# A change to a kernel

A Trainium2 kernel in raw Bass. Each change is traced through the code before it is run; then its result is given, and at the end why.

## The inputs

From the reference program:

~~~python
kernel_name = 'mk_gps_d1_gnn_r8_bff6d9'
~~~

The reference program's inputs, by name, type and shape:

~~~text
x: float32 [384, 1024]
src: int32 [12288]
dst: int32 [12288]
edge_type_5: int32 [12288]
L0_gnn_edge_type_weights: float32 [4]
L0_gnn_wq: float32 [1024, 1024]
L0_gnn_bq: float32 [1024]
L0_gnn_wk: float32 [1024, 1024]
L0_gnn_bk: float32 [1024]
L0_gnn_wv: float32 [1024, 1024]
L0_gnn_bv: float32 [1024]
L0_gnn_wiq: float32 [1024, 1024]
L0_gnn_biq: float32 [1024]
L0_gnn_wik: float32 [1024, 1024]
L0_gnn_bik: float32 [1024]
L0_gnn_wiv: float32 [1024, 1024]
L0_gnn_biv: float32 [1024]
L0_gnn_wo: float32 [1024, 1024]
L0_gnn_bo: float32 [1024]
L0_mix_Wq: float32 [1024, 1024]
L0_mix_bq: float32 [1024]
L0_mix_Wk: float32 [1024, 1024]
L0_mix_bk: float32 [1024]
L0_mix_Wv: float32 [1024, 1024]
L0_mix_bv: float32 [1024]
L0_mix_Wo: float32 [1024, 1024]
L0_mix_bo: float32 [1024]
L0_ffn_base_W: float32 [1024, 1024]
L0_ffn_base_b: float32 [1024]
L0_ffn_disc_mu: float32 [8, 1024]
L0_ffn_disc_sigma: float32 [8, 1024]
L0_ffn_down_W: float32 [8, 1024, 64]
L0_ffn_down_b: float32 [8, 64]
L0_ffn_up_W: float32 [8, 64, 1024]
L0_ffn_up_b: float32 [8, 1024]
L0_ffn_conv_W: float32 [8, 1024, 1024]
L0_ffn_conv_b: float32 [8, 1024]
~~~

## The kernel

This version passes the check below. Parts that the changes do not touch are left out, as marked.

~~~python
from contextlib import ExitStack
import concourse.bass as bass
from concourse import mybir
F32 = mybir.dt.float32
F32R = mybir.dt.float32r
I32 = mybir.dt.int32
U32 = mybir.dt.uint32
ALU = mybir.AluOpType
ACT = mybir.ActivationFunctionType
X = mybir.AxisListType.X
ds = bass.ds
P = 128
N = 384
D = 1024
NT = N // P
KB = D // P
HD = 64
HALF = 512
E = 12288
CH = E // P
CJ = 3
STEPS = CH // CJ
STREAMS = 4
DEEP = CH // STREAMS
QUARTERS = (1, 2, 3, 0)
DEAD = 262144.0
EXPERTS = 8
R = 64
EPS = 1e-5
SCALE = 1.0 / HD ** 0.5
ABSENT = -1e30
SLOTS = 3
WARM = 21
FILL = 4
FIRST = 32
QUAD = 32
NQ = P // QUAD
JOBS = 40
SPARE = 4
A_SLOTS = (0, 1, 2, SLOTS + SPARE - 1)
A_USES = [(A_SLOTS[a % 4], a // 4) for a in range(FIRST)]
A_BANKS = (0, 1, 6, 7)
DEPTH = len(A_SLOTS) - 1
def slot_use(r):
    return r % SLOTS, FIRST // 4 + r // SLOTS
V2_JOBS = ((0, 1, 2, 3), (5, 6, 7, 8))
K2_FIRST = 4
def pair_jobs(j):
    first = 9 + 4 * j
    if j == KB - 1:
        return None, first + 1, first, first + 2
    return first, first + 1, first + 2, first + 3
TAIL = [slot_use(JOBS + b) for b in range(23)]
SPARE_FIRST = (0, 0, 0, FIRST // 4)
C_USES = TAIL[:16]
E_USES = [(SLOTS + n, SPARE_FIRST[n]) for n in range(SPARE)] + TAIL[16:20]
V_USES = [(SLOTS + n, SPARE_FIRST[n] + 1) for n in range(SPARE)] + TAIL[20:23] + [(SLOTS, 2)]
BIAS_ROW = 96
def score_bank(h, t):
    return 1 if h and t == NT - 1 else 2 + 3 * h + t
V2_BANKS = ((2, 3, 4), (5, 6, 7))
C_BANKS = ((3, 4, 6), (0, 5, 2))
E_BANKS = ((3, 2, 6), (0, 4, 5))
V_BANKS = (1, 7)
LN_BANKS = ((6, 4, 2), (6, 4, 0))
C_ID, C_TRI, C_ONES, C_EIDX, C_ONE, C_ALL = 0, 128, 256, 384, 392, 520
def gps_layer(nc, x, out, weights, conv, down, upT, up_b, down_b, conv_b, disc, bias_cols,
              rows, edge_weights, edge_rows, edge_cols, consts):
    with ExitStack() as ctx:
        def sb(name, shape, dt):
            return ctx.enter_context(nc.sbuf_tensor(name, shape, dt))
        def sem(name):
            return ctx.enter_context(nc.semaphore(name))
        key_dram = nc.dram_tensor("key_dram", [CH, P], F32, kind="Internal").ap()
        turn_dram = [nc.dram_tensor(f"turn{h}", [P, NT * N], F32, kind="Internal").ap() for h in range(2)]
        tables = [nc.dram_tensor(f"table{g}", [N * N, 1], F32, kind="Internal").ap() for g in range(STREAMS)]
# ... lines 77 to 86 left out
        U = sb("U", [P, 6 * D], F32)
        x_rows = U[:, 0:NT * D].rearrange("p (t d) -> p t d", t=NT)
# ... lines 89 to 105 left out
        cst = sb("cst", [P, C_ALL], F32)
# ... lines 107 to 133 left out
        PS = ctx.enter_context(nc.psum_tensor("PS", [P, 8, HALF], F32))
        raw += [V2[:].rearrange("p k n -> p (k n)")[:, n * D:(n + 1) * D] for n in range(3)]
        raw += [mask[:].rearrange("p t n -> p (t n)")[:, 0:D]]
        for part, k_tile, p_tile in ((w_hi, T1[0], probT[0]), (w_lo, T1[1], probT[1])):
# ... lines 138 to 140 left out
        k2f = U[:, NT * D:2 * NT * D]
        blank = Q2[:, 0:NT, :]
        bare = U[:, 4608:4608 + NT * P].rearrange("p (t n) -> p t n", t=NT)
        bias_rows = k2f[BIAS_ROW:BIAS_ROW + 2, 0:D]
        raw_down = k2f[:, D:D + KB * R].rearrange("p (k r) -> p k r", k=KB)
        raw_up = k2f[:, D + 512:D + 512 + KB * R].rearrange("p (k r) -> p k r", k=KB)
        raw_upb = k2f[:, 2 * D:2 * D + KB]
        raw_downb = k2f[:, 2 * D + 8:2 * D + 9]
        h_low = k2f[:, 2 * D + 16:2 * D + 16 + N]
        h_sum = k2f[:, 2 * D + 400:2 * D + 400 + N]
# ... lines 151 to 153 left out
        t0h = T0[0][:].rearrange("p k n -> p (k n)")
        t0l = T0[1][:].rearrange("p k n -> p (k n)")
        wd = t0h[:, 0:KB * P].rearrange("p (k m) -> p k m", k=KB)
        hT = [t0h[:, D:D + N], t0h[:, D + N:D + 2 * N]]
        aug = [t0l[:, c * D:(c + 1) * D].rearrange("p (k m) -> p k m", k=KB) for c in range(2)]
        pc = [T2[c][:].rearrange("p k n -> p (k n)")[:, 0:D] for c in range(2)]
        disc_in = sb("disc_in", [P, 2, EXPERTS, KB], F32)
# ... lines 161 to 251 left out
        small_in = sem("small_in")
        convb_in = sem("convb_in")
        down_hi = sem("down_hi")
        down_ready = sem("down_ready")
        aug_hi = sem("aug_hi")
        aug_ready = sem("aug_ready")
        aug_zero = sem("aug_zero")
        hdown_done = sem("hdown_done")
        hlow_ready = sem("hlow_ready")
        h_step = sem("h_step")
        hT_hi = sem("hT_hi")
        hT_ready = sem("hT_ready")
        pc_hi = sem("pc_hi")
        base_in = sem("base_in")
        pc_zero = sem("pc_zero")
        bias_hi = sem("bias_hi")
        bias_ready = sem("bias_ready")
        pc_ready = sem("pc_ready")
        y_done = sem("y_done")
        y_ready = sem("y_ready")
        stored = sem("stored")
        block = ctx.enter_context(nc.Block())
        @block.sync
        def _(sp):
            def load_weights(slot, use, src):
                sp.wait_ge(lo_ready[slot], use + 1)
                sp.dma_start(raw[slot][:], src).then_inc(w_in[slot], 16)
            for t in range(NT):
                sp.dma_start(x_rows[:, t, 0:HALF], x[t * P:(t + 1) * P, 0:HALF]).then_inc(x_in[t][0], 16)
            sp.wait_ge(x_in[1][0], 16)
            load_weights(*A_USES[0], weights[0])
            sp.wait_ge(x_in[2][0], 16)
            load_weights(*A_USES[1], weights[1])
            sp.dma_start(cst[:, C_TRI:C_ALL], consts[:, C_TRI:C_ALL]).then_inc(cst_in, 16)
            sp.dma_start(erow_i, edge_rows).then_inc(edges_in, 16)
            sp.dma_start(ecol_i, edge_cols).then_inc(edges_in, 16)
# ... lines 288 to 304 left out
            def blocks_out(j, h):
                sp.wait_ge(block_ready, j * 6 + 3 * h + 3)
                if j:
                    sp.wait_ge(turned_in[h], 64 * j)
                sp.dma_start(turn_dram[h], blocks).then_inc(block_out, 16)
            def turned_back(j, h):
                sp.wait_ge(block_out, 16 * (2 * j + h + 1))
                if h and j:
                    sp.wait_ge(pT_ready, 2 * j)
                for c in range(NQ):
                    sp.dma_start(landing[h][c * QUAD:(c + 1) * QUAD, :].rearrange("j (a y) -> j a y", a=NQ),
                                 turn_dram[h].rearrange("(a j) (c y) -> c j a y", a=NQ, c=NQ)[c]
                                 ).then_inc(turned_in[h], 16)
# ... lines 318 to 337 left out
            for e in range(4, 8):
                load_weights(*E_USES[e], weights[72 + 16 + e])
            sp.wait_ge(x2_turned, NT)
            sp.dma_start(bias_rows[0:1, :], rows[2:3, :]).then_inc(base_in, 16)
            sp.wait_ge(idx_ready, 1)
            expert = sp.value_load(pick_i[0:1, 0:1], min_val=0, max_val=EXPERTS - 1)
            sp.dma_start(raw_down, down[ds(expert, 1)].rearrange("a p k r -> (a p) k r")).then_inc(small_in, 16)
            sp.dma_start(raw_up, upT[ds(expert, 1)].rearrange("a p k r -> (a p) k r")).then_inc(small_in, 16)
            sp.dma_start(raw_upb, up_b[ds(expert, 1)].rearrange("a p k -> (a p) k")).then_inc(small_in, 16)
            sp.dma_start(raw_downb[0:R, :], down_b[ds(expert, 1)].rearrange("a r o -> (a r) o")).then_inc(small_in, 16)
            sp.dma_start(bias_rows[1:2, :], conv_b[ds(expert, 1)]).then_inc(convb_in, 16)
            for b, (s, use) in enumerate(V_USES):
                load_weights(s, use, conv[ds(expert * 8 + b, 1)].rearrange("a p n -> (a p) n"))
            for half in range(2):
                c = slice(half * HALF, (half + 1) * HALF)
                for t in range(NT):
                    sp.wait_ge(y_ready, half * NT + t + 1)
                    sp.dma_start(out[t * P:(t + 1) * P, c], x_rows[:, t, c]).then_inc(stored, 16)
            sp.wait_ge(stored, 16 * 2 * NT)
        @block.gpsimd
        def _(pool):
            def split_lo(slot, use):
                pool.wait_ge(hi_ready[slot], use + 1)
                pool.tensor_tensor(w_lo[slot][:], raw[slot][:], w_hi[slot][:].bitcast(F32),
                                   ALU.subtract).then_inc(lo_ready[slot], 1)
            pool.dma_start(ew[:], edge_weights.partition_broadcast(P)).then_inc(ew_in, 16)
            given = [(lo_ready[s], 1) for s in range(SLOTS + SPARE)] + [
                (w_used[s], 1) for s in range(SLOTS + SPARE)] + [
# ... lines 366 to 377 left out
            for k in range(CH):
# ... lines 379 to 381 left out
                pool.indirect_dma_start(
                    tables[g], bass.IndirectOffsetOnAxis(ap=where[:, k:k + 1], axis=0),
                    evalue[:, k:k + 1], None, bounds_check=N * N - 1,
                    oob_is_err=False).then_inc(scattered[g], 16)
            for g, into in enumerate([mask[:]] + later):
                pool.wait_ge(scattered[g], 16 * (DEEP + 1))
# ... lines 388 to 391 left out
            def mix_lo(j):
                pool.wait_ge(mh_ready, j + 1)
                pool.tensor_tensor(T2[1][:, j, :], mix_v, T2[0][:, j, :].bitcast(F32),
                                   ALU.subtract).then_inc(ml_ready, 1)
            def out_lo(j):
                pool.wait_ge(oh_ready, j + 1)
                high, low = (T0[c][:, j, :].rearrange("p (t a i) -> p a t i", t=NT, a=NQ) for c in range(2))
                pool.tensor_tensor(low, attn_o.rearrange("p (a t i) -> p a t i", t=NT, a=NQ), high.bitcast(F32),
                                   ALU.subtract).then_inc(ol_ready, 1)
            def values(j):
                mine = v2_rows[:, :, j * P:(j + 1) * P].rearrange("p t (h d) -> p t h d", h=2)
                pool.wait_ge(v_copied, 2 * NT)
                if j:
                    pool.wait_ge(pv_done, 2 * j)
                pool.tensor_copy(vs[:, :, :, 0:HD], mine).then_inc(vh_ready, 1)
                pool.wait_ge(vh_ready, j + 1)
                pool.tensor_tensor(vs[:, :, :, HD:P], mine, vs[:, :, :, 0:HD].bitcast(F32),
                                   ALU.subtract).then_inc(vs_ready, 1)
            for j in range(KB):
                if j:
# ... lines 412 to 419 left out
                if j == KB - 1:
                    pool.wait_ge(ql_ready, KB)
                    pool.dma_start(row_bo, rows[0:2, :].partition_broadcast(P)).then_inc(rows_in, 16)
            mix_lo(KB - 1)
            pool.wait_ge(ml_ready, KB)
            pool.wait_ge(pT_ready, KB * 2 - 1)
            pool.wait_ge(block_ready, KB * 6)
            pool.wait_ge(feat_ready, KB)
            pool.dma_start(x_rows, x.rearrange("(t p) d -> p t d", p=P)).then_inc(xr_in, 16)
            out_lo(KB - 1)
            pool.wait_ge(ol_ready, KB)
            pool.wait_ge(w_used[C_USES[15][0]], C_USES[15][1] + 2)
            pool.memset(t0l[:, 0:2 * D].bitcast(F32), 0.0).then_inc(aug_zero, 1)
            pool.wait_ge(aug_zero, 1)
            pool.memset(hT[0][R:P, :].bitcast(F32), 0.0).then_inc(aug_zero, 1)
            pool.wait_ge(aug_zero, 2)
            pool.memset(hT[1][R:P, :].bitcast(F32), 0.0).then_inc(aug_zero, 1)
            pool.wait_ge(aug_zero, 3)
            pool.memset(hT[0][R:R + 1, :].bitcast(F32), 1.0).then_inc(aug_zero, 1)
            pool.wait_ge(aug_zero, 4)
            pool.memset(hT[0][BIAS_ROW:BIAS_ROW + 2, :].bitcast(F32), 1.0).then_inc(aug_zero, 1)
            pool.wait_ge(aug_zero, 5)
            for part in range(2):
                pool.memset(pc[part][BIAS_ROW:P, :].bitcast(F32), 0.0).then_inc(pc_zero, 1)
                pool.wait_ge(pc_zero, part + 1)
            split_lo(*E_USES[7])
        @block.scalar
        def _(act):
            def split_hi(slot, use):
                act.wait_ge(w_in[slot], use * 16 + 16)
                act.wait_ge(w_used[slot], use + 1)
                act.activation(w_hi[slot][:], raw[slot][:], ACT.Copy).then_inc(hi_ready[slot], 1)
            def guess_rstd(n):
                t = n % NT
                act.wait_ge(var_ready, t + 3)
                act.activation(rstd[:, 1, t:t + 1], rstd[:, 0, t:t + 1], ACT.Sqrt).then_inc(rstd_guess, 1)
            def norm_rows(which, done):
                guess_rstd(NT * which)
                guess_rstd(NT * which + 1)
                act.wait_ge(rstd_ready, 2)
                act.activation(xn_rows[:, 1, :], x_rows[:, 1, :], ACT.Identity, scale=rstd[:, 2, 1:2],
                               bias=rstd[:, 3, 1:2]).then_inc(done, 1)
                guess_rstd(NT * which + 2)
            def turned(t, which=0):
                b = LN_BANKS[which][t]
                return PS[:, b:b + 2, :].rearrange("p b (k n) -> p (b k) n", k=4), slice(t * P, (t + 1) * P)
            for t in range(NT):
                act.dma_start(x_rows[:, t, HALF:D], x[t * P:(t + 1) * P, HALF:D]).then_inc(x_in[t][1], 16)
            act.dma_start(cst[:, 0:C_TRI], consts[:, 0:C_TRI]).then_inc(id_in, 16)
            act.wait_ge(warm_ready, 1)
            act.activation(tiny[:, 24:25], w_lo[2][:, 0:1].bitcast(F32), ACT.Sqrt)
# ... lines 471 to 477 left out
            for t in range(NT):
                act.wait_ge(xt_turned, t + 1)
                banks, r = turned(t)
                ks = slice(0, 4 if t == 2 else KB)
                act.activation(xT[0][:, ks, r], banks[:, ks, :], ACT.Copy).then_inc(xt_hi, 1)
                if t == 0:
                    split_hi(*A_USES[0])
# ... lines 485 to 492 left out
            for a in range(FIRST):
# ... lines 494 to 504 left out
                if a == KB:
                    act.wait_ge(cst_in, 16)
                    act.activation(head_ones[:], cst[:, C_ONES:C_ONES + P], ACT.Copy).then_inc(aprep, 1)
            def v2_out(half):
                slot, use = slot_use(V2_JOBS[half][3])
                for t in range(NT):
                    if half and t < NT - 1:
                        act.wait_ge(v_tile, t + 1)
                    else:
                        act.wait_ge(w_used[slot], use + 2)
                    act.activation(v2_rows[:, t, half * HALF:(half + 1) * HALF], PS[:, V2_BANKS[half][t], :],
                                   ACT.Copy).then_inc(v_copied, 1)
            def k2_hi(j, r):
                slot, use = slot_use(r)
                act.wait_ge(w_used[slot], use + 2)
                act.activation(k_part[0], PS[:, 0, 0:N], ACT.Identity,
                               bias=bias[:, 4 * KB + j:4 * KB + j + 1]).then_inc(kh_ready, 1)
            def q2_hi(j):
                if j:
                    act.wait_ge(score_done, 6 * j)
                act.activation(q_part[0][:], Q2[:, j, :], ACT.Copy).then_inc(qh_ready, 1)
# ... lines 526 to 537 left out
            def turned_hi(j, h):
                act.wait_ge(turned_in[h], 64 * (j + 1))
                act.wait_ge(pv_done, 2 * j + h)
                act.activation(probT[0][:].rearrange("p m (a x) -> p a m x", a=NQ),
                               landing[h].rearrange("p (a m x) -> p a m x", a=NQ, m=NT),
                               ACT.Copy).then_inc(pT_hi, 1)
# ... lines 544 to 547 left out
                def exps(h):
                    act.wait_ge(nmax_ready, j * 2 + (h + 1))
                    for t in range(NT):
                        act.activation(prob[:, h, t, :], prob[:, h, t, :], ACT.Exp, bias=nmax[:, h, t:t + 1],
                                       scale=SCALE, accum_out=ssum[:, h, t:t + 1]).then_inc(exp_done, 1)
                def normalise(h):
                    act.wait_ge(recip_done, j * 2 + (h + 1))
                    for t in range(NT):
                        act.activation(prob[:, h, t, :], prob[:, h, t, :], ACT.Copy,
                                       scale=rsum[:, h, t:t + 1]).then_inc(prob_ready, 1)
                def square(dst, bank, n, r):
                    slot, use = slot_use(r)
                    act.wait_ge(w_used[slot], use + 2)
                    act.activation(dst, PS[:, bank, 0:N], ACT.Square,
                                   bias=bias[:, n * KB + j:n * KB + j + 1]).then_inc(sq_done, 1)
# ... lines 563 to 595 left out
            def mix_value(j, rv):
                slot, use = slot_use(rv)
                act.wait_ge(w_used[slot], use + 2)
                if j:
                    act.wait_ge(ml_ready, j)
                act.activation(mix_v, PS[:, 1, 0:N], ACT.Identity,
                               bias=bias[:, 8 * KB + j:8 * KB + j + 1]).then_inc(mixv_ready, 1)
            def pv_copy(j, h):
                act.wait_ge(pv_done, j * 2 + (h + 1))
                if j and h == 0:
                    act.wait_ge(ol_ready, j)
                rows_in_psum = slice(64 * (1 - h), 64 * (1 - h) + 64)
                act.activation(attn_o[64 * h:64 * h + 64, :], PS[rows_in_psum, 7, 0:N],
                               ACT.Copy).then_inc(pv_copied, 1)
            def mix_hi(j):
                act.wait_ge(mix_ready, j + 2)
                act.activation(T2[0][:, j, :], mix_v, ACT.Copy).then_inc(mh_ready, 1)
            def out_hi(j):
                act.wait_ge(o_summed, j * 2 + 3)
                act.activation(T0[0][:, j, :].rearrange("p (t a i) -> p a t i", t=NT, a=NQ),
                               attn_o.rearrange("p (a t i) -> p a t i", t=NT, a=NQ), ACT.Copy).then_inc(oh_ready, 1)
            for j in range(KB):
                pair(j)
# ... lines 619 to 626 left out
            def x2_high(t):
                act.wait_ge(x2_turned, t + 1)
                banks, r = turned(t, 1)
                act.activation(xT[0][:, :, r], banks, ACT.Copy).then_inc(x2_hi, 1)
            def x2_copy(t):
                act.wait_ge(x2_done, t + 1)
                banks, r = turned(t, 1)
                act.activation(xn_T[:, :, r], banks, ACT.Copy).then_inc(x2_copied, 1)
            act.wait_ge(pv_done, 2 * KB)
            for b in range(5, 16):
# ... lines 637 to 659 left out
                act.activation(sq_junk_act, xn_T[:, k, :], ACT.Square,
                               accum_out=moments[:, 1, k:k + 1]).then_inc(moment_sq, 1)
            split_hi(*E_USES[7])
            for b in range(5):
                split_hi(*V_USES[b])
            act.wait_ge(hdown_done, 1)
            act.activation(h_low[0:R, :], PS[R:2 * R, 7, 0:N], ACT.Copy).then_inc(hlow_ready, 1)
            split_hi(*V_USES[5])
            act.wait_ge(h_step, 2)
            act.activation(hT[0][0:R, :], h_sum[0:R, :], ACT.Copy).then_inc(hT_hi, 1)
            split_hi(*V_USES[6])
            split_hi(*V_USES[7])
            for half in range(2):
                slot, use = V_USES[4 * half + 3]
                act.wait_ge(w_used[slot], use + 2)
                act.activation(pc[0][0:BIAS_ROW, half * HALF:(half + 1) * HALF], PS[0:BIAS_ROW, V_BANKS[half], :],
                               ACT.Copy).then_inc(pc_hi, 1)
        @block.vector
        def _(dve):
            normed = [0]
            def step(ins):
                normed[0] += 1
                ins.then_inc(norm_step, 1)
                dve.wait_ge(norm_step, normed[0])
            def half_stats(t, c):
                dve.bn_stats(stats[:, t, c, :], x_rows[:, t, c * HALF:(c + 1) * HALF]).then_inc(norm_step, 1)
                normed[0] += 1
            def row_stats(t):
                dve.wait_ge(norm_step, normed[0])
                step(dve.bn_aggr(mv[:, t, :], stats[:, t, :, :].rearrange("p c s -> p (c s)")))
                dve.tensor_scalar(rstd[:, 0, t:t + 1], mv[:, t, 1:2], EPS, None, ALU.add).then_inc(var_ready, 1)
            def row_norm(which, t, done):
                v, y, z, m = (rstd[:, c, t:t + 1] for c in range(4))
                dve.wait_ge(rstd_guess, t + 3)
# ... lines 694 to 700 left out
                if which or t != 1:
                    dve.tensor_scalar(xn_rows[:, t, :], x_rows[:, t, :], mv[:, t, 0:1], z,
                                      ALU.subtract, ALU.mult).then_inc(done, 1)
            def turned(t, which=0):
                b = LN_BANKS[which][t]
                return PS[:, b:b + 2, :].rearrange("p b (k n) -> p (b k) n", k=4), slice(t * P, (t + 1) * P)
            dve.memset(w_lo[2][:, 0:P + HALF].bitcast(F32), 0.0).then_inc(warm_ready, 1)
            def first_stats(t):
                for c in range(2):
                    dve.wait_ge(x_in[t][c], 16)
                    half_stats(t, c)
            def first_var(ts):
                dve.wait_ge(norm_step, normed[0])
                for t in ts:
                    dve.bn_aggr(mv[:, t, :], stats[:, t, :, :].rearrange("p c s -> p (c s)")).then_inc(norm_step, 1)
                normed[0] += len(ts)
                dve.wait_ge(norm_step, normed[0])
                c = slice(ts[0], ts[-1] + 1)
                dve.tensor_scalar(rstd[:, 0, c], mv[:, c, 1], EPS, None, ALU.add).then_inc(var_ready, 1)
            def first_roots(ts, guess):
                c = slice(ts[0], ts[-1] + 1)
                v, y, z = (rstd[:, n, c] for n in range(3))
                dve.wait_ge(rstd_guess, guess)
                step(dve.reciprocal(y, y))
                step(dve.tensor_tensor(z, y, v, ALU.mult))
                step(dve.scalar_tensor_tensor(out=z, in0=z, scalar=-0.5, in1=y, op0=ALU.mult, op1=ALU.mult))
                step(dve.scalar_tensor_tensor(out=z, in0=z, scalar=1.5, in1=y, op0=ALU.add, op1=ALU.mult))
# ... lines 728 to 736 left out
            for t in (1, 2):
                dve.tensor_scalar(xn_rows[:, t, :], x_rows[:, t, :], mv[:, t, 0:1], rstd[:, 2, t:t + 1],
                                  ALU.subtract, ALU.mult).then_inc(xn_ready, 1)
            def split_weights(slot, use):
                dve.wait_ge(hi_ready[slot], use + 1)
                dve.tensor_tensor(w_lo[slot][:], raw[slot][:], w_hi[slot][:].bitcast(F32),
                                  ALU.subtract).then_inc(lo_ready[slot], 1)
# ... lines 744 to 810 left out
            def default_diagonal():
                dve.wait_ge(first_mask_in, 16)
                dve.wait_ge(id_in, 16)
                for t in range(NT):
                    dve.scalar_tensor_tensor(out=bare[:, t, :], in0=mask[:, t, t * P:(t + 1) * P], scalar=ABSENT,
                                             in1=ident, op0=ALU.is_equal, op1=ALU.mult).then_inc(diag_step, 1)
                dve.wait_ge(diag_step, NT)
                for t in range(NT):
                    dve.copy_predicated(mask[:, t, t * P:(t + 1) * P], bare[:, t, :].bitcast(U32),
                                        ew[:, 3:4].broadcast_to([P, P])).then_inc(diag_step, 1)
                dve.wait_ge(diag_step, 2 * NT)
            def merge_table(g):
                dve.wait_ge(table_in[g], 16)
                dve.tensor_scalar(present, later[g], ABSENT, None, ALU.not_equal).then_inc(mask_step, 1)
                dve.wait_ge(mask_step, 2 * g + 1)
                dve.copy_predicated(mask[:].rearrange("p t n -> p (t n)"),
                                    present.bitcast(U32).rearrange("p t n -> p (t n)"),
                                    later[g].rearrange("p t n -> p (t n)")).then_inc(mask_step, 1)
                dve.wait_ge(mask_step, 2 * g + 2)
# ... lines 830 to 842 left out
            def k2_lo(j):
                dve.wait_ge(kh_ready, j + 1)
                dve.scalar_tensor_tensor(out=k_part[1], in0=PS[:, 0, 0:N],
                                         scalar=bias[:, 4 * KB + j:4 * KB + j + 1], in1=k_part[0].bitcast(F32),
                                         op0=ALU.add, op1=ALU.subtract).then_inc(kl_ready, 1)
            def q2_lo(j):
                dve.wait_ge(qh_ready, j + 1)
                dve.tensor_tensor(q_part[1][:], Q2[:, j, :], q_part[0][:].bitcast(F32),
                                  ALU.subtract).then_inc(ql_ready, 1)
# ... lines 852 to 862 left out
            def pv_sum(j, h):
                r = slice(64 * h, 64 * h + 64)
                dve.wait_ge(pv_copied, j * 2 + (h + 1))
                dve.scalar_tensor_tensor(out=attn_o[r, :], in0=PS[r, 7, 0:N],
                                         scalar=bias[r, 5 * KB + j:5 * KB + j + 1], in1=attn_o[r, :],
                                         op0=ALU.add, op1=ALU.add).then_inc(o_summed, 1)
            def turned_lo(j, h):
                dve.wait_ge(pT_hi, 2 * j + h + 1)
                dve.tensor_tensor(probT[1][:].rearrange("p m (a x) -> p a m x", a=NQ),
                                  landing[h].rearrange("p (a m x) -> p a m x", a=NQ, m=NT),
                                  probT[0][:].rearrange("p m (a x) -> p a m x", a=NQ).bitcast(F32),
                                  ALU.subtract).then_inc(pT_ready, 1)
# ... lines 875 to 890 left out
                def reciprocals(h):
                    dve.wait_ge(exp_done, j * 6 + (3 * h + 3))
                    dve.reciprocal(rsum[:, h, :], ssum[:, h, :]).then_inc(recip_done, 1)
                def turn_blocks(h):
                    dve.wait_ge(block_out, 16 * (2 * j + h))
                    for t in range(NT):
                        dve.wait_ge(prob_ready, j * 6 + 3 * h + t + 1)
                        dve.transpose(blocks.rearrange("p (c m t i) -> p t m c i", c=NQ, m=NT, t=NT)[:, t],
                                      prob[:, h, t, :].rearrange("p (m c i) -> p m c i", m=NT, c=NQ)
                                      ).then_inc(block_ready, 1)
# ... lines 901 to 937 left out
            def add_rows(r):
                if r:
                    dve.wait_ge(res_ready, r * NT)
                for t in range(NT):
                    dve.tensor_tensor(x_rows[:, t, :], x_rows[:, t, :], row_bo[:, r, :], ALU.add).then_inc(res_ready, 1)
            def add_sums(half, t):
                c = slice(half * HALF, (half + 1) * HALF)
                if half and t < NT - 1:
                    dve.wait_ge(c_done, t + 1)
                else:
                    slot, use = C_USES[8 * half + 7]
                    dve.wait_ge(w_used[slot], use + 2)
                dve.tensor_tensor(x_rows[:, t, c], PS[:, C_BANKS[half][t], :], x_rows[:, t, c],
                                  ALU.add).then_inc(x2_ready, 1)
            def x2_low(t):
                dve.wait_ge(x2_hi, t + 1)
                banks, r = turned(t, 1)
                dve.tensor_tensor(xT[1][:, :, r], banks, xT[0][:, :, r].bitcast(F32),
                                  ALU.subtract).then_inc(x2_done, 1)
            for b in range(5, 16):
                split_weights(*C_USES[b])
# ... lines 959 to 985 left out
            dve.wait_ge(x2_copied, NT)
            dve.tensor_reduce(moments[:, 0, :], xn_T, X, ALU.add).then_inc(moment_done, 1)
            for k in range(3):
                if k:
# ... lines 990 to 993 left out
            def lstep(ins):
                ls[0] += 1
                ins.then_inc(loss_step, 1)
                dve.wait_ge(loss_step, ls[0])
# ... lines 998 to 1014 left out
            lstep(dve.tensor_scalar(loss[:, 4, 0:1], loss[:, 4, 0:1], float(EXPERTS - 1), None, ALU.min))
            dve.tensor_copy(pick_i[:], loss[:, 4, 0:1]).then_inc(idx_ready, 1)
            dve.wait_ge(small_in, 64)
            dve.wait_ge(aug_zero, 5)
            dve.tensor_copy(wd[:, :, 0:R], raw_down).then_inc(down_hi, 1)
            dve.tensor_copy(aug[0][:, :, 0:R], raw_up).then_inc(aug_hi, 1)
            dve.tensor_copy(aug[0][:, :, R:R + 1], raw_upb.unsqueeze(2)).then_inc(aug_hi, 1)
            dve.wait_ge(down_hi, 1)
            dve.tensor_tensor(wd[:, :, R:P], raw_down, wd[:, :, 0:R].bitcast(F32), ALU.subtract).then_inc(down_ready, 1)
            dve.wait_ge(aug_hi, 2)
            dve.tensor_tensor(aug[1][:, :, 0:R], raw_up, aug[0][:, :, 0:R].bitcast(F32), ALU.subtract).then_inc(aug_ready, 1)
            dve.tensor_tensor(aug[1][:, :, R:R + 1], raw_upb.unsqueeze(2), aug[0][:, :, R:R + 1].bitcast(F32),
                              ALU.subtract).then_inc(aug_ready, 1)
            def split_p(half):
                c = slice(half * HALF, (half + 1) * HALF)
                dve.wait_ge(pc_hi, half + 1)
                dve.tensor_tensor(pc[1][0:BIAS_ROW, c], PS[0:BIAS_ROW, V_BANKS[half], :],
                                  pc[0][0:BIAS_ROW, c].bitcast(F32), ALU.subtract).then_inc(pc_ready, 1)
            split_weights(*V_USES[0])
            dve.wait_ge(convb_in, 16)
            dve.wait_ge(base_in, 16)
            dve.wait_ge(pc_zero, 2)
            dve.tensor_copy(pc[0][BIAS_ROW:BIAS_ROW + 2, :], bias_rows).then_inc(bias_hi, 1)
            dve.wait_ge(bias_hi, 1)
            dve.tensor_tensor(pc[1][BIAS_ROW:BIAS_ROW + 2, :], bias_rows,
                              pc[0][BIAS_ROW:BIAS_ROW + 2, :].bitcast(F32), ALU.subtract).then_inc(bias_ready, 1)
            for b in (1, 2, 3):
                split_weights(*V_USES[b])
            dve.wait_ge(hlow_ready, 1)
            dve.tensor_tensor(h_sum[0:R, :], PS[0:R, 7, 0:N], h_low[0:R, :], ALU.add).then_inc(h_step, 1)
            dve.wait_ge(h_step, 1)
            dve.tensor_scalar(h_sum[0:R, :], h_sum[0:R, :], raw_downb[0:R, :], 0.0, ALU.add, ALU.max).then_inc(h_step, 1)
            split_weights(*V_USES[4])
            split_weights(*V_USES[5])
            dve.wait_ge(hT_hi, 1)
            dve.tensor_tensor(hT[1][0:R, :], h_sum[0:R, :], hT[0][0:R, :].bitcast(F32), ALU.subtract).then_inc(hT_ready, 1)
            split_weights(*V_USES[6])
            split_weights(*V_USES[7])
            split_p(0)
            split_p(1)
            def final_rows(half):
                c = slice(half * HALF, (half + 1) * HALF)
                for t in range(NT):
                    dve.wait_ge(y_done, half * NT + t + 1)
                    dve.tensor_tensor(x_rows[:, t, c], PS[:, E_BANKS[half][t], :], x_rows[:, t, c],
                                      ALU.add).then_inc(y_ready, 1)
            final_rows(0)
            final_rows(1)
        @block.tensor
        def _(pe):
            def turn(t, turned, which=0, halves=False):
                for k in range(KB):
                    last = pe.transpose(PS[:, LN_BANKS[which][t] + k // 4, (k % 4) * P:(k % 4 + 1) * P],
                                        xn_rows[:, t, k * P:(k + 1) * P], ident)
                    if halves and k == 3:
                        last.then_inc(turned, 1)
                last.then_inc(turned, 1)
            def column_job(slot, use, src, bank):
                o = PS[:, bank, 0:N]
                pe.wait_ge(hi_ready[slot], use + 1)
                for part in range(2):
                    for k in range(KB):
                        pe.matmul(o, w_hi[slot][:, k * P:(k + 1) * P], src[part][:, k, :],
                                  start=(k == 0 and part == 0), stop=False)
                pe.wait_ge(lo_ready[slot], use + 2)
                for k in range(KB):
                    wl = w_lo[slot][:, k * P:(k + 1) * P]
                    last = pe.matmul(o, wl, src[0][:, k, :], start=False, stop=(k == KB - 1))
                last.then_inc(w_used[slot], 1)
            def rows_of(bank, src, weights_in, part, slot, kp, k2, t, start, stop):
                return pe.matmul(bank, src[part][:, 2 * kp + k2, t * P:(t + 1) * P],
                                 weights_in[slot][:, k2 * HALF:(k2 + 1) * HALF], start=start, stop=stop)
            def row_block(slot, use, src, banks, kp, first, final=False):
                pe.wait_ge(hi_ready[slot], use + 1)
                for part in range(2):
                    for k2 in range(2):
                        for t in range(NT):
                            rows_of(banks[t], src, w_hi, part, slot, kp, k2, t,
                                    first and part == 0 and k2 == 0, False)
                pe.wait_ge(lo_ready[slot], use + 2)
                for k2 in range(2):
                    for t in range(NT):
                        last = rows_of(banks[t], src, w_lo, 0, slot, kp, k2, t, False, final and k2 == 1)
                last.then_inc(w_used[slot], 1)
# ... lines 1099 to 1126 left out
            def first_part(r, ks):
                for k in ks:
                    pe.matmul(PS[:, A_BANKS[0], r], w_hi[A_SLOTS[0]][:, k * P:(k + 1) * P],
                              xT[0][:, k, r], start=(r.start == 0 and k == 0), stop=False)
            def whole_part(a, wide, part, start, stop):
                for k in range(KB):
                    last = pe.matmul(PS[:, A_BANKS[a], 0:N], wide[A_SLOTS[a]][:, k * P:(k + 1) * P],
                                     xT[part][:, k, :], start=(start and k == 0), stop=(stop and k == KB - 1))
                return last
# ... lines 1136 to 1186 left out
            def pv(j, h):
                pe.wait_ge(pT_ready, j * 2 + (h + 1))
                pe.wait_ge(vs_ready, j + 1)
                pe.wait_ge(o_summed, j * 2 + (h + 1))
                for m in range(NT):
                    for part in range(2):
                        last = pe.matmul(PS[:, 7, 0:N], vs[:, m, h, :], probT[part][:, m, :],
                                         start=(m == 0 and part == 0), stop=(m == NT - 1 and part == 1))
                last.then_inc(pv_done, 1)
            def coefficients(j):
                pe.wait_ge(feat_hi, j + 1)
                pe.matmul(PS[:, 0, 0:N], head_ones[:], feat[0], start=True, stop=False)
                pe.wait_ge(feat_ready, j + 1)
                pe.matmul(PS[:, 0, 0:N], head_ones[:], feat[1], start=False, stop=True).then_inc(coeff_done, 1)
            pe.wait_ge(aprep, 3)
            for j in range(KB):
# ... lines 1203 to 1258 left out
            for b in range(4):
                row_block(*E_USES[4 + b], xT, [PS[:, n, :] for n in E_BANKS[1]], b, b == 0)
                if b == 0:
                    pe.wait_ge(cst_in, 16)
                    pe.wait_ge(loss_step, 7)
                    pe.matmul(PS[:, 7, 0:EXPERTS], ones_f32, loss[:, 0, :], start=True, stop=True).then_inc(loss_sum, 1)
            def y_sums(half):
                c = slice(half * HALF, (half + 1) * HALF)
                pe.wait_ge(pc_ready, half + 1)
                for t in range(NT):
                    r = slice(t * P, (t + 1) * P)
                    o = PS[:, E_BANKS[half][t], :]
                    pe.matmul(o, hT[0][:, r], pc[0][:, c], start=False, stop=False)
                    pe.matmul(o, hT[1][:, r], pc[0][:, c], start=False, stop=False)
                    pe.matmul(o, hT[0][:, r], pc[1][:, c], start=False, stop=True).then_inc(y_done, 1)
            def x_down():
                pe.wait_ge(down_ready, 1)
                for k in range(KB):
                    for part in range(2):
                        last = pe.matmul(PS[:, 7, 0:N], wd[:, k, :], xT[part][:, k, :],
                                         start=(k == 0 and part == 0), stop=(k == KB - 1 and part == 1))
                last.then_inc(hdown_done, 1)
            x_down()
            pe.wait_ge(aug_ready, 2)
            for b, (s, use) in enumerate(V_USES):
                half, kp = b // 4, b % 4
                o = PS[:, V_BANKS[half], :]
# ... lines 1286 to 1295 left out
                                     start=False, stop=(kp == 3 and k2 == 1))
                last.then_inc(w_used[s], 1)
            pe.wait_ge(hT_ready, 1)
            pe.wait_ge(bias_ready, 1)
            y_sums(0)
            y_sums(1)
def columns(w):
    return w.reshape(KB, P, KB, P).transpose(2, 1, 0, 3).reshape(KB, P, D)
def halves(w):
    return w.reshape(4, 2, P, 2, HALF).transpose(3, 0, 2, 1, 4).reshape(8, P, D)
def kernel(**inputs):
# ... lines 1307 to 1326 left out
    consts = np.zeros((P, C_ALL), np.float32)
    consts[:, C_ID:C_ID + P] = np.eye(P)
    consts[:, C_TRI:C_TRI + P] = lane[None, :] > lane[:, None]
    consts[:, C_ONES:C_ONES + P] = lane[None, :] // HD == lane[:, None] // HD
    consts[:, C_EIDX:C_EIDX + EXPERTS] = np.arange(EXPERTS)
    consts[:, C_ONE:C_ONE + P] = 1.0
    arrays = {
        "x": a["x"],
        "weights": weights,
        "conv": conv,
# ... lines 1337 to 1351 left out
    args = {k: nc.dram_tensor(k, v.shape, mybir.dt.from_np(v.dtype), kind="ExternalInput").ap()
            for k, v in arrays.items()}
    out = nc.dram_tensor("out", (N, D), F32, kind="ExternalOutput").ap()
# ... lines 1355 to 1358 left out
~~~

## The check

Each version is built for the chip and then run in the instruction-level simulator with its race detector on. The run must end, and the outputs must be finite and agree with the reference within bounds. A version can fail by a data race, a semaphore race, a deadlock, NaN or inf, wrong values, a read of memory that it has not written, or a refusal by the build. The simulator fills memory that was never written with NaN and refuses most reads of bytes that still belong to an earlier tile.

## Change 1, to the kernel above

~~~diff
--- before.py
+++ after.py
@@ -55,7 +55,8 @@
 C_USES = TAIL[:16]
 E_USES = [(SLOTS + n, SPARE_FIRST[n]) for n in range(SPARE)] + TAIL[16:20]
 V_USES = [(SLOTS + n, SPARE_FIRST[n] + 1) for n in range(SPARE)] + TAIL[20:23] + [(SLOTS, 2)]
-BIAS_ROW = 96
+SIDE_ROW = 96
+SIDE_ROWS = 5
 def score_bank(h, t):
     return 1 if h and t == NT - 1 else 2 + 3 * h + t
 V2_BANKS = ((2, 3, 4), (5, 6, 7))
@@ -63,7 +64,7 @@
 E_BANKS = ((3, 2, 6), (0, 4, 5))
 V_BANKS = (1, 7)
 LN_BANKS = ((6, 4, 2), (6, 4, 0))
-C_ID, C_TRI, C_ONES, C_EIDX, C_ONE, C_ALL = 0, 128, 256, 384, 392, 520
+C_ID, C_TRI, C_ONES, C_EIDX, C_ONE, C_PART, C_ALL = 0, 128, 256, 384, 392, 520, 521
 def gps_layer(nc, x, out, weights, conv, down, upT, up_b, down_b, conv_b, disc, bias_cols,
               rows, edge_weights, edge_rows, edge_cols, consts):
     with ExitStack() as ctx:
@@ -141,7 +142,10 @@
         k2f = U[:, NT * D:2 * NT * D]
         blank = Q2[:, 0:NT, :]
         bare = U[:, 4608:4608 + NT * P].rearrange("p (t n) -> p t n", t=NT)
-        bias_rows = k2f[BIAS_ROW:BIAS_ROW + 2, 0:D]
+        side = slice(SIDE_ROW, SIDE_ROW + SIDE_ROWS)
+        bias_rows = k2f[side, 0:D]
+        part_of = cst[side, C_PART:C_PART + 1]
+        spill = k2f[:, D:D + HALF]
         raw_down = k2f[:, D:D + KB * R].rearrange("p (k r) -> p k r", k=KB)
         raw_up = k2f[:, D + 512:D + 512 + KB * R].rearrange("p (k r) -> p k r", k=KB)
         raw_upb = k2f[:, 2 * D:2 * D + KB]
@@ -154,7 +158,7 @@
         t0h = T0[0][:].rearrange("p k n -> p (k n)")
         t0l = T0[1][:].rearrange("p k n -> p (k n)")
         wd = t0h[:, 0:KB * P].rearrange("p (k m) -> p k m", k=KB)
-        hT = [t0h[:, D:D + N], t0h[:, D + N:D + 2 * N]]
+        h_main, h_side = t0h[:, D:D + N], t0h[:, D + N:D + 2 * N]
         aug = [t0l[:, c * D:(c + 1) * D].rearrange("p (k m) -> p k m", k=KB) for c in range(2)]
         pc = [T2[c][:].rearrange("p k n -> p (k n)")[:, 0:D] for c in range(2)]
         disc_in = sb("disc_in", [P, 2, EXPERTS, KB], F32)
@@ -255,7 +259,13 @@
         down_ready = sem("down_ready")
         aug_hi = sem("aug_hi")
         aug_ready = sem("aug_ready")
-        aug_zero = sem("aug_zero")
+        aug_again = sem("aug_again")
+        side_const = sem("side_const")
+        h_low_in = sem("h_low_in")
+        h_copied = sem("h_copied")
+        pc_row = sem("pc_row")
+        y_spilt = sem("y_spilt")
+        y_added = sem("y_added")
         hdown_done = sem("hdown_done")
         hlow_ready = sem("hlow_ready")
         h_step = sem("h_step")
@@ -338,21 +348,22 @@
             for e in range(4, 8):
                 load_weights(*E_USES[e], weights[72 + 16 + e])
             sp.wait_ge(x2_turned, NT)
-            sp.dma_start(bias_rows[0:1, :], rows[2:3, :]).then_inc(base_in, 16)
+            sp.dma_start(bias_rows[0:3, :], rows[2, :].partition_broadcast(3)).then_inc(base_in, 16)
             sp.wait_ge(idx_ready, 1)
             expert = sp.value_load(pick_i[0:1, 0:1], min_val=0, max_val=EXPERTS - 1)
             sp.dma_start(raw_down, down[ds(expert, 1)].rearrange("a p k r -> (a p) k r")).then_inc(small_in, 16)
             sp.dma_start(raw_up, upT[ds(expert, 1)].rearrange("a p k r -> (a p) k r")).then_inc(small_in, 16)
             sp.dma_start(raw_upb, up_b[ds(expert, 1)].rearrange("a p k -> (a p) k")).then_inc(small_in, 16)
             sp.dma_start(raw_downb[0:R, :], down_b[ds(expert, 1)].rearrange("a r o -> (a r) o")).then_inc(small_in, 16)
-            sp.dma_start(bias_rows[1:2, :], conv_b[ds(expert, 1)]).then_inc(convb_in, 16)
+            for n in (3, 4):
+                sp.dma_start(bias_rows[n:n + 1, :], conv_b[ds(expert, 1)]).then_inc(convb_in, 16)
             for b, (s, use) in enumerate(V_USES):
                 load_weights(s, use, conv[ds(expert * 8 + b, 1)].rearrange("a p n -> (a p) n"))
-            for half in range(2):
+            for half, t, done, count in ((0, 0, y_ready, 1), (0, 2, y_ready, 2), (1, 0, y_ready, 3),
+                                         (0, 1, y_added, 1), (1, 1, y_ready, 4), (1, 2, y_ready, 5)):
                 c = slice(half * HALF, (half + 1) * HALF)
-                for t in range(NT):
-                    sp.wait_ge(y_ready, half * NT + t + 1)
-                    sp.dma_start(out[t * P:(t + 1) * P, c], x_rows[:, t, c]).then_inc(stored, 16)
+                sp.wait_ge(done, count)
+                sp.dma_start(out[t * P:(t + 1) * P, c], x_rows[:, t, c]).then_inc(stored, 16)
             sp.wait_ge(stored, 16 * 2 * NT)
         @block.gpsimd
         def _(pool):
@@ -429,20 +440,21 @@
             out_lo(KB - 1)
             pool.wait_ge(ol_ready, KB)
             pool.wait_ge(w_used[C_USES[15][0]], C_USES[15][1] + 2)
-            pool.memset(t0l[:, 0:2 * D].bitcast(F32), 0.0).then_inc(aug_zero, 1)
-            pool.wait_ge(aug_zero, 1)
-            pool.memset(hT[0][R:P, :].bitcast(F32), 0.0).then_inc(aug_zero, 1)
-            pool.wait_ge(aug_zero, 2)
-            pool.memset(hT[1][R:P, :].bitcast(F32), 0.0).then_inc(aug_zero, 1)
-            pool.wait_ge(aug_zero, 3)
-            pool.memset(hT[0][R:R + 1, :].bitcast(F32), 1.0).then_inc(aug_zero, 1)
-            pool.wait_ge(aug_zero, 4)
-            pool.memset(hT[0][BIAS_ROW:BIAS_ROW + 2, :].bitcast(F32), 1.0).then_inc(aug_zero, 1)
-            pool.wait_ge(aug_zero, 5)
-            for part in range(2):
-                pool.memset(pc[part][BIAS_ROW:P, :].bitcast(F32), 0.0).then_inc(pc_zero, 1)
-                pool.wait_ge(pc_zero, part + 1)
+            pool.memset(h_side[R:P, :].bitcast(F32), 0.0).then_inc(side_const, 1)
+            pool.wait_ge(side_const, 1)
+            pool.memset(h_side[R:R + 1, :].bitcast(F32), 1.0).then_inc(side_const, 1)
+            pool.wait_ge(side_const, 2)
+            pool.memset(h_side[side, :].bitcast(F32), 1.0).then_inc(side_const, 1)
+            pool.wait_ge(side_const, 3)
+            pool.memset(pc[1][SIDE_ROW:P, :].bitcast(F32), 0.0).then_inc(pc_zero, 1)
+            pool.wait_ge(pc_zero, 1)
             split_lo(*E_USES[7])
+            pool.wait_ge(hT_hi, 1)
+            pool.tensor_copy(h_side[0:R, :], h_main[0:R, :].bitcast(F32)).then_inc(h_copied, 1)
+            pool.wait_ge(h_low_in, 2)
+            pool.memset(h_main[R:R + 1, :].bitcast(F32), 1.0).then_inc(hT_ready, 1)
+            pool.wait_ge(y_spilt, 1)
+            pool.tensor_tensor(x_rows[:, 1, 0:HALF], spill, x_rows[:, 1, 0:HALF], ALU.add).then_inc(y_added, 1)
         @block.scalar
         def _(act):
             def split_hi(slot, use):
@@ -660,20 +672,27 @@
                 act.activation(sq_junk_act, xn_T[:, k, :], ACT.Square,
                                accum_out=moments[:, 1, k:k + 1]).then_inc(moment_sq, 1)
             split_hi(*E_USES[7])
+            act.wait_ge(small_in, 64)
+            act.activation(aug[0][:, :, R + 1:P], raw_up[:, :, 1:R], ACT.Copy).then_inc(aug_again, 1)
             for b in range(5):
                 split_hi(*V_USES[b])
             act.wait_ge(hdown_done, 1)
             act.activation(h_low[0:R, :], PS[R:2 * R, 7, 0:N], ACT.Copy).then_inc(hlow_ready, 1)
             split_hi(*V_USES[5])
             act.wait_ge(h_step, 2)
-            act.activation(hT[0][0:R, :], h_sum[0:R, :], ACT.Copy).then_inc(hT_hi, 1)
+            act.activation(h_main[0:R, :], h_sum[0:R, :], ACT.Copy).then_inc(hT_hi, 1)
             split_hi(*V_USES[6])
             split_hi(*V_USES[7])
             for half in range(2):
                 slot, use = V_USES[4 * half + 3]
                 act.wait_ge(w_used[slot], use + 2)
-                act.activation(pc[0][0:BIAS_ROW, half * HALF:(half + 1) * HALF], PS[0:BIAS_ROW, V_BANKS[half], :],
-                               ACT.Copy).then_inc(pc_hi, 1)
+                c = slice(half * HALF, (half + 1) * HALF)
+                act.activation(pc[0][:, c], PS[:, V_BANKS[half], :], ACT.Copy).then_inc(pc_hi, 1)
+                act.wait_ge(bias_ready, 1)
+                act.activation(pc[1][SIDE_ROW:SIDE_ROW + 1, c], PS[0:1, V_BANKS[half], :],
+                               ACT.Copy).then_inc(pc_row, 1)
+            act.wait_ge(y_done, 2)
+            act.activation(spill, PS[:, E_BANKS[0][1], :], ACT.Copy).then_inc(y_spilt, 1)
         @block.vector
         def _(dve):
             normed = [0]
@@ -1015,7 +1034,6 @@
             lstep(dve.tensor_scalar(loss[:, 4, 0:1], loss[:, 4, 0:1], float(EXPERTS - 1), None, ALU.min))
             dve.tensor_copy(pick_i[:], loss[:, 4, 0:1]).then_inc(idx_ready, 1)
             dve.wait_ge(small_in, 64)
-            dve.wait_ge(aug_zero, 5)
             dve.tensor_copy(wd[:, :, 0:R], raw_down).then_inc(down_hi, 1)
             dve.tensor_copy(aug[0][:, :, 0:R], raw_up).then_inc(aug_hi, 1)
             dve.tensor_copy(aug[0][:, :, R:R + 1], raw_upb.unsqueeze(2)).then_inc(aug_hi, 1)
@@ -1025,19 +1043,22 @@
             dve.tensor_tensor(aug[1][:, :, 0:R], raw_up, aug[0][:, :, 0:R].bitcast(F32), ALU.subtract).then_inc(aug_ready, 1)
             dve.tensor_tensor(aug[1][:, :, R:R + 1], raw_upb.unsqueeze(2), aug[0][:, :, R:R + 1].bitcast(F32),
                               ALU.subtract).then_inc(aug_ready, 1)
+            dve.wait_ge(aug_again, 1)
+            dve.tensor_tensor(aug[1][:, :, R + 1:P], raw_up[:, :, 1:R], aug[0][:, :, R + 1:P].bitcast(F32),
+                              ALU.subtract).then_inc(aug_ready, 1)
             def split_p(half):
                 c = slice(half * HALF, (half + 1) * HALF)
                 dve.wait_ge(pc_hi, half + 1)
-                dve.tensor_tensor(pc[1][0:BIAS_ROW, c], PS[0:BIAS_ROW, V_BANKS[half], :],
-                                  pc[0][0:BIAS_ROW, c].bitcast(F32), ALU.subtract).then_inc(pc_ready, 1)
+                dve.tensor_tensor(pc[1][0:SIDE_ROW, c], PS[0:SIDE_ROW, V_BANKS[half], :],
+                                  pc[0][0:SIDE_ROW, c].bitcast(F32), ALU.subtract).then_inc(pc_ready, 1)
             split_weights(*V_USES[0])
-            dve.wait_ge(convb_in, 16)
+            dve.wait_ge(convb_in, 32)
             dve.wait_ge(base_in, 16)
-            dve.wait_ge(pc_zero, 2)
-            dve.tensor_copy(pc[0][BIAS_ROW:BIAS_ROW + 2, :], bias_rows).then_inc(bias_hi, 1)
+            dve.wait_ge(pc_zero, 1)
+            dve.tensor_copy(pc[1][side, :], bias_rows).then_inc(bias_hi, 1)
             dve.wait_ge(bias_hi, 1)
-            dve.tensor_tensor(pc[1][BIAS_ROW:BIAS_ROW + 2, :], bias_rows,
-                              pc[0][BIAS_ROW:BIAS_ROW + 2, :].bitcast(F32), ALU.subtract).then_inc(bias_ready, 1)
+            dve.scalar_tensor_tensor(out=pc[1][side, :], in0=pc[1][side, :].bitcast(F32), scalar=part_of, in1=bias_rows,
+                                     op0=ALU.mult, op1=ALU.add).then_inc(bias_ready, 1)
             for b in (1, 2, 3):
                 split_weights(*V_USES[b])
             dve.wait_ge(hlow_ready, 1)
@@ -1047,19 +1068,23 @@
             split_weights(*V_USES[4])
             split_weights(*V_USES[5])
             dve.wait_ge(hT_hi, 1)
-            dve.tensor_tensor(hT[1][0:R, :], h_sum[0:R, :], hT[0][0:R, :].bitcast(F32), ALU.subtract).then_inc(hT_ready, 1)
+            dve.tensor_tensor(h_main[R:P, :], h_sum[0:R, :], h_main[0:R, :].bitcast(F32), ALU.subtract).then_inc(h_low_in, 1)
+            dve.wait_ge(side_const, 3)
+            dve.tensor_tensor(h_side[SIDE_ROW:SIDE_ROW + 1, :], h_sum[0:1, :], h_main[0:1, :].bitcast(F32),
+                              ALU.subtract).then_inc(h_low_in, 1)
             split_weights(*V_USES[6])
             split_weights(*V_USES[7])
+            def final_rows(half, t):
+                c = slice(half * HALF, (half + 1) * HALF)
+                dve.wait_ge(y_done, half * NT + t + 1)
+                dve.tensor_tensor(x_rows[:, t, c], PS[:, E_BANKS[half][t], :], x_rows[:, t, c],
+                                  ALU.add).then_inc(y_ready, 1)
             split_p(0)
+            final_rows(0, 0)
             split_p(1)
-            def final_rows(half):
-                c = slice(half * HALF, (half + 1) * HALF)
-                for t in range(NT):
-                    dve.wait_ge(y_done, half * NT + t + 1)
-                    dve.tensor_tensor(x_rows[:, t, c], PS[:, E_BANKS[half][t], :], x_rows[:, t, c],
-                                      ALU.add).then_inc(y_ready, 1)
-            final_rows(0)
-            final_rows(1)
+            final_rows(0, 2)
+            for t in range(NT):
+                final_rows(1, t)
         @block.tensor
         def _(pe):
             def turn(t, turned, which=0, halves=False):
@@ -1262,15 +1287,12 @@
                     pe.wait_ge(cst_in, 16)
                     pe.wait_ge(loss_step, 7)
                     pe.matmul(PS[:, 7, 0:EXPERTS], ones_f32, loss[:, 0, :], start=True, stop=True).then_inc(loss_sum, 1)
-            def y_sums(half):
-                c = slice(half * HALF, (half + 1) * HALF)
-                pe.wait_ge(pc_ready, half + 1)
-                for t in range(NT):
-                    r = slice(t * P, (t + 1) * P)
-                    o = PS[:, E_BANKS[half][t], :]
-                    pe.matmul(o, hT[0][:, r], pc[0][:, c], start=False, stop=False)
-                    pe.matmul(o, hT[1][:, r], pc[0][:, c], start=False, stop=False)
-                    pe.matmul(o, hT[0][:, r], pc[1][:, c], start=False, stop=True).then_inc(y_done, 1)
+            def y_main(half, t):
+                pe.matmul(PS[:, E_BANKS[half][t], :], h_main[:, t * P:(t + 1) * P],
+                          pc[0][:, half * HALF:(half + 1) * HALF], start=False, stop=False)
+            def y_side(half, t):
+                pe.matmul(PS[:, E_BANKS[half][t], :], h_side[:, t * P:(t + 1) * P],
+                          pc[1][:, half * HALF:(half + 1) * HALF], start=False, stop=True).then_inc(y_done, 1)
             def x_down():
                 pe.wait_ge(down_ready, 1)
                 for k in range(KB):
@@ -1279,7 +1301,7 @@
                                          start=(k == 0 and part == 0), stop=(k == KB - 1 and part == 1))
                 last.then_inc(hdown_done, 1)
             x_down()
-            pe.wait_ge(aug_ready, 2)
+            pe.wait_ge(aug_ready, 3)
             for b, (s, use) in enumerate(V_USES):
                 half, kp = b // 4, b % 4
                 o = PS[:, V_BANKS[half], :]
@@ -1296,9 +1318,19 @@
                                      start=False, stop=(kp == 3 and k2 == 1))
                 last.then_inc(w_used[s], 1)
             pe.wait_ge(hT_ready, 1)
-            pe.wait_ge(bias_ready, 1)
-            y_sums(0)
-            y_sums(1)
+            pe.wait_ge(h_copied, 1)
+            pe.wait_ge(pc_ready, 1)
+            pe.wait_ge(pc_row, 1)
+            for t in range(NT):
+                y_main(0, t)
+                y_side(0, t)
+            pe.wait_ge(pc_hi, 2)
+            for t in range(NT):
+                y_main(1, t)
+            pe.wait_ge(pc_ready, 2)
+            pe.wait_ge(pc_row, 2)
+            for t in range(NT):
+                y_side(1, t)
 def columns(w):
     return w.reshape(KB, P, KB, P).transpose(2, 1, 0, 3).reshape(KB, P, D)
 def halves(w):
@@ -1330,6 +1362,7 @@
     consts[:, C_ONES:C_ONES + P] = lane[None, :] // HD == lane[:, None] // HD
     consts[:, C_EIDX:C_EIDX + EXPERTS] = np.arange(EXPERTS)
     consts[:, C_ONE:C_ONE + P] = 1.0
+    consts[[SIDE_ROW + 2, SIDE_ROW + 4], C_PART] = -1.0
     arrays = {
         "x": a["x"],
         "weights": weights,
~~~

### Trace

1. The diff, in order.
- `BIAS_ROW` becomes `SIDE_ROW = 96` with `SIDE_ROWS = 5`; `C_PART` = 520 and `C_ALL` = 521 widen `cst` by one column.
- `bias_rows` now covers partitions 96..100. `part_of` and `spill` (k2f columns 1024..1535) are new. `hT` becomes `h_main`, `h_side`.
- Semaphore `aug_zero` goes; seven semaphores are added.
- SP: the base row is broadcast to three rows, conv_b is loaded twice, and the stores are reordered over `y_ready` and `y_added`.
- Pool: memsets of `h_side` and `pc[1]`, a copy, a memset of `h_main` row 64, and a final add.
- ACT: second copy of `raw_up`, full-height `pc[0]`, one row into `pc[1]`, and the spill of bank 2.
- DVE: third part of `aug[1]`, multiply-add for the biases, low half of h into `h_main`, reordered final rows.
- PE: three matmuls per block become two.

2. Does the algebra survive? `aug` columns are 0..63 up, 64 up_b, 65..127 up columns 1..63 again, so P has rows 0..63, bias at 64, and copies of 1..63 at 65..127. `h_main` holds hi(h) at 0..63, 1.0 at 64, and lo(h)[1..63] at 65..127. Against `pc[0]` that gives hi·hi + bias_hi + lo·hi for rows 1..63. `h_side` holds hi(h), 1.0 at 64, zero at 65..95, lo(h)[0] at 96, 1.0 at 97..100, zero beyond. `pc[1]` holds lo(P) at 0..95 and hi of P row 0 at 96. All three cross products are present once.

3. The bias rows: `tensor_copy(pc[1][side, :], bias_rows)` stores the rounded values. The next instruction computes rounded·part + bias. At 97 and 99 part is 0, giving the rounded bias; at 98 and 100 part is -1, giving the low part. Rows 97 and 98 are base, 99 and 100 conv_b. Row 96 gets base and is overwritten by ACT after `act.wait_ge(bias_ready, 1)`. The sums match.

4. Are the new operands legal? The multiply-add has all three SBUF inputs at partition 96. `h_main[R:P]` is written from two inputs at partition 0. The row for 96 reads `h_sum[0:1]` and `h_main[0:1]`, both at 0. Pool touches only SBUF: `spill`, `x_rows`, `h_side`, `h_main`, `pc[1]`. `rows[2, :].partition_broadcast(3)` is [3, 1024], as the destination is.

5. Is every byte written before its read? With `aug_zero` gone, both `aug` parts have columns 0..63, 64 and 65..127 written, and PE waits `aug_ready` 3. DVE waits `aug_again` 1 before the third subtract, so PE also sees ACT's write. `pc[1]` 101..127 comes from the memset, reaching PE through `pc_zero`, `bias_ready`, `pc_row`. `pc[0]` is written over all 128 partitions.

6. Removing `dve.wait_ge(aug_zero, 5)` also removed the tie to `w_used[C_USES[15]]`. Could DVE or ACT overwrite T0 while PE reads it? Both wait `small_in` 64, which follows `idx_ready`, which follows `x2_copied` and hence the end of job C: `add_sums` waits `slot, use = C_USES[8 * half + 7]`. That chain reaches the last C matmul.

7. `h_main` row 64: DVE writes 64..127 with `h_low_in` 1, then `h_side[96]` with 2. Pool waits `h_low_in` 2 before its memset of row 64 and then raises `hT_ready`. DVE waits `side_const` 3 before writing row 96. Pool's copy to `h_side[0:R]` has `h_copied`, which PE waits. Ordered.

8. Spill: it covers k2f 1024..1535, exactly `raw_down`; `raw_up` begins at 1536. `raw_down`'s last DVE read raises `down_ready`, which precedes `x_down` on PE and so `y_done` 2. PE matmuls complete in order, so `y_done` 2 does mean that block (0,1) is finished. PE then writes bank 6 and banks 0, 4, 5, while ACT reads bank 2.

9. Counts and cycles. DVE raises `y_ready` for (0,0), (0,2), (1,0), (1,1), (1,2) = 1..5, matching SP's tuple. `final_rows(0, 0)` precedes `split_p(1)`; it needs `y_done` 1, which needs `pc_ready` 1 and `pc_row` 1 only. ACT's half 1 needs the V weights' last job, before `y_main` on PE. `convb_in` 32 needs both DMAs. The new ACT wait on `small_in` comes after `split_hi(*E_USES[7])`, so PE can still finish job E. No cycle.

10. `cst` column 520 arrives with `cst_in`. DVE has no printed wait near the read, but ACT waited `cst_in` at `a == KB`, and DVE depends on many later ACT results.

11. Two engines on the V banks. ACT reads bank 1 into `pc[0]` and raises `pc_hi` 1. Next on ACT comes `activation(pc[1][SIDE_ROW:SIDE_ROW + 1, c], PS[0:1, V_BANKS[half], :]`, which waits only `bias_ready` 1. DVE's `split_p(0)` waits `pc_hi` 1 and reads `PS[0:SIDE_ROW, 1, :]`. Is there an order between them? `bias_ready` is raised before `split_weights` of V 1..7, so it is long met. `pc_row` is awaited by PE only; `pc_ready` by PE only. Nothing orders the ACT row read and the DVE read, and both begin on the same event. Both touch bank 1, partitions 0..31.

12. Does read against read count? The Trainium skill's PSUM page states that ScalarE-read with VectorE-read on one bank × 32-partition quadrant raises `PSUM_COLLISION`, and that colliding readers mostly get wrong data. Before the change ACT read each V bank once and DVE followed through `pc_hi`. Elsewhere `x2_copy` waits `x2_done`, so ACT's second read of those banks comes after DVE's read. The new row read has no such wait on `pc_ready`.

13. The same happens for half 1: ACT's row read of bank 7 follows `pc_hi` 2, while `split_p(1)` reads bank 7. DVE may be delayed there by `final_rows(0, 0)`, but no semaphore separates the two. The destinations, `pc[1]` row 96 and rows 0..95, are disjoint, so only the bank access is at issue.

14. Weighing. Values, counts, coverage and ordering of SBUF bytes all close. What remains is the unordered pair on bank 1, then on bank 7. It is near certain to overlap in time, and is the first fault if bank conflicts between readers are checked. If only a read with a write counts, the version would pass. The forecast is a PSUM bank conflict at ACT's row-0 copy against `split_p(0)`.

Verdict before the run: it fails with a data race (chance of passing: 35 in 100).

### Result

The version failed with a data race.

~~~text
PsumBankConflict: PSUM bank conflict (core 0): DVE READ(PS) and the earlier Activation READ(PS) both use PSUM bank 1, partitions 0-31, and nothing orders them: the earlier instruction is Activation instruction #376 and engine DVE is only synchronized with Activation instructions through #375.
Prior Instruction I-2108 : ACT Activation wait:S[bias_ready]>=1 out=[dt.float32r@T2_lo_set+294912:[[3072, 1], [1, 512]]] in=[dt.float32@PS_set+512:[[4096, 1], [1, 512]], 0, 1, 0] func=ActivationFunctionType.Copy  update:S[pc_row]++1
Current Instruction I-3384 : DVE TensorTensor wait:S[pc_hi]>=1 out=[dt.float32r@T2_lo_set:[[3072, 96], [1, 512]]] in=[dt.float32@PS_set+512:[[4096, 96], [1, 512]], dt.float32@T2_hi_set:[[3072, 96], [1, 512]]] op=AluOpType.subtract  update:S[pc_ready]++1
Prior Instruction Traceback:
  File
~~~

## Trying a fix

Steps 11 to 13 found it: Activation #376, updating `pc_row`, is the row read of bank 1, while `TensorTensor` in `split_p(0)` waits only `pc_hi`, hence DVE's knowledge ending at #375. Waiting on `pc_row` in `split_p` orders both halves and leaves ACT's path unchanged.

~~~diff
--- before.py
+++ after.py
@@ -1050,4 +1050,5 @@
                 c = slice(half * HALF, (half + 1) * HALF)
                 dve.wait_ge(pc_hi, half + 1)
+                dve.wait_ge(pc_row, half + 1)
                 dve.tensor_tensor(pc[1][0:SIDE_ROW, c], PS[0:SIDE_ROW, V_BANKS[half], :],
                                   pc[0][0:SIDE_ROW, c].bitcast(F32), ALU.subtract).then_inc(pc_ready, 1)
~~~

ACT raises `pc_row` once per half, so counts 1 and 2 put each row read before the DVE read of bank 1 or 7. ACT's row read needs only `bias_ready`, which DVE raises before `split_p(0)`, and ACT reaches both rows before its `y_done` wait, so no cycle appears. No bytes move. The remaining risk is a second fault in the new spill, stores or constants that the first stop hid; their printed waits appear to close. Chance of passing: 85 in 100.

The patched version passed the check.

The pass confirms that ordering DVE after ACT's row read clears the conflict, for bank 7 as for bank 1; the patched version was not run on a chip. It cures the fault and gives up only the overlap of the row read with DVE's subtraction. In the forecast, "needs only `bias_ready`" is too narrow: that is its own wait, but ACT's queue also puts it behind `w_used` and the full-height copy.

## Why change 1 failed

The rule comes from the Trainium skill's PSUM page: two engines on one bank and quadrant collide, reads against reads included. Before the change, ACT read each V bank once here and DVE followed through `pc_hi`. The page reports error status 1004 and mostly wrong data, so the failing version is at risk on a chip whenever the two reads overlap in time; that overlap was not run.

The trace in hindsight. The forecast was right. Step 11 found the pair and step 12 the rule.

Step 9 is false in "needs `pc_ready` 1 and `pc_row` 1 only": `y_done` 1 also needs `hT_ready` 1, `h_copied` 1 and all eight V jobs ahead of it on PE. None of these depends on `split_p(1)`, so no cycle follows.

Step 11 is false in "both begin on the same event": DVE starts on `pc_hi` 1, while ACT's row read waits only `bias_ready` 1, behind the full-height copy in ACT's queue. The missing order stands.

Step 12 is loose in "ACT read each V bank once": bank 7 was also read earlier into `h_low`, with DVE's read of that bank ordered after it by `hlow_ready`. For the reads of P it holds.

Step 6 leans on left-out lines for where `add_sums` is called, and "near certain to overlap in time" in step 14 is a guess. The result settles the doubt over reads against reads: the checker counts them.

To carry over. When a change adds a second PSUM read after the increment that releases another engine onto that bank, check that a wait orders the two engines in that bank and quadrant, even if both only read.
